# A change to a kernel

A Trainium2 kernel in Tile for eight cores. Each change is traced through the code before it is run; then its result is given, and at the end why.

## The inputs

From the reference program:

~~~python
kernel_name = 'mk_xattn_seq_d2_seqx_r2_ca45b9'
~~~

The reference program's inputs, by name, type and shape, before any split over the cores:

~~~text
x: bfloat16 [8, 512, 512]
ctx_1024: bfloat16 [8, 512, 512]
L0_xattn_Wq: bfloat16 [512, 512]
L0_xattn_Wk: bfloat16 [512, 512]
L0_xattn_Wv: bfloat16 [512, 512]
L1_xattn_gq: bfloat16 [512]
L1_xattn_bq: bfloat16 [512]
L1_xattn_gkv: bfloat16 [512]
L1_xattn_bkv: bfloat16 [512]
L1_xattn_Wq: bfloat16 [512, 512]
L1_xattn_Wkv: bfloat16 [512, 1024]
L1_xattn_Wproj: bfloat16 [512, 512]
L1_xattn_bproj: bfloat16 [512]
L1_xattn_gm: bfloat16 [512]
L1_xattn_bm: bfloat16 [512]
L1_xattn_W1: bfloat16 [512, 2048]
L1_xattn_b1: bfloat16 [2048]
L1_xattn_W2: bfloat16 [2048, 512]
L1_xattn_b2: bfloat16 [512]
~~~

## The kernel

This version passes the check below.

~~~python
import concourse.bass as bass
from concourse import mybir
from concourse.libnrt import (
    PhysicalAddress,
    get_dma_mask_from_physical,
    logical_to_physical_core_id,
)
from concourse.masks import make_identity
BF = mybir.dt.bfloat16
F32 = mybir.dt.float32
I32 = mybir.dt.int32
ACT = mybir.ActivationFunctionType
ALU = mybir.AluOpType
P = 128
D = 512
HID = 2048
SCALE = 32.0 ** -0.5
EPS = 1e-5
GROUP = [list(range(8))]
def input_shard_spec():
    return {}
def kernel(tc, ins, outs):
    nc = tc.nc
    x, ctx = ins["x"], ins["ctx_1024"]
    w0 = [ins["L0_xattn_Wq"], ins["L0_xattn_Wk"], ins["L0_xattn_Wv"]]
    out = outs[0]
    pid = nc.sync.partition_id()
    hf = pid % 2
    g0 = pid // 2
    V, S, T, G = nc.vector, nc.scalar, nc.tensor, nc.gpsimd
    with (
        tc.sbuf_pool(name="const", bufs=1) as cp,
        tc.sbuf_pool(name="work", bufs=1) as wp,
        tc.psum_pool(name="ps_s", bufs=2) as ps_s,
        tc.psum_pool(name="ps_a", bufs=2) as ps_a,
        tc.psum_pool(name="ps_g", bufs=2) as ps_g,
    ):
        ctx0 = cp.tile([P, 4, D], BF, tag="A", name="ctx0")
        c0v = ctx[0].rearrange("(t p) d -> p t d", p=P)
        S.dma_start(ctx0[:, 0:2], c0v[:, 0:2])
        S.dma_start(ctx0[:, 2:4], c0v[:, 2:4])
        vecs = cp.tile([40, P], BF, name="vecs")
        order = ["gkv", "bkv", "gq", "bq", "gm", "bm", "b1"]
        for i, n in enumerate(order):
            v = ins["L1_xattn_" + n]
            r = v.shape[0] // P
            S.dma_start(vecs[4 * i:4 * i + r, :], v.rearrange("(r p) -> r p", p=P))
        S.preload_act_table_set("natural_log_exp_and_others")
        w0t = cp.tile([P, 3, D], BF, name="w0t")
        x0h = cp.tile([P, 2, D], BF, name="x0h")
        for i in (1, 0):
            nc.sync.dma_start(w0t[:, i, :], w0[i][bass.ds(g0 * P, P), :])
        nc.sync.dma_start(x0h[:], x[0, bass.ds(hf * 256, 256), :].rearrange("(t p) d -> p t d", p=P))
        nc.sync.dma_start(w0t[:, 2, :], w0[2][bass.ds(g0 * P, P), :])
        yc = cp.tile([P, 4, D], BF, tag="C", name="yc")
        nc.sync.dma_start(yc[:], ctx[bass.ds(pid, 1), :, :].rearrange("a (t p) d -> p (a t) d", p=P))
        wkv = cp.tile([P, 4, 2 * D], BF, name="wkv")
        nc.sync.dma_start(wkv[:], ins["L1_xattn_Wkv"].rearrange("(k p) c -> p k c", p=P))
        xo = cp.tile([P, 4, D], BF, name="xo")
        nc.sync.dma_start(xo[:], x[bass.ds(pid, 1), :, :].rearrange("a (t p) d -> p (a t) d", p=P))
        wq = cp.tile([P, 4, D], BF, name="wq")
        nc.sync.dma_start(wq[:], ins["L1_xattn_Wq"].rearrange("(k p) c -> p k c", p=P))
        wpr = cp.tile([P, 4, D], BF, name="wpr")
        nc.sync.dma_start(wpr[:], ins["L1_xattn_Wproj"].rearrange("(k p) c -> p k c", p=P))
        w1 = cp.tile([P, 4, HID], BF, name="w1")
        nc.sync.dma_start(w1[:], ins["L1_xattn_W1"].rearrange("(k p) c -> p k c", p=P))
        w2 = cp.tile([P, 16, D], BF, name="w2")
        nc.sync.dma_start(w2[:], ins["L1_xattn_W2"].rearrange("(k p) c -> p k c", p=P))
        ident = cp.tile([P, P], BF, name="ident")
        make_identity(nc, ident[:])
        bprb = cp.tile([P, D], BF, name="bprb")
        G.dma_start(bprb[:], ins["L1_xattn_bproj"][None, :].to_broadcast([P, D]))
        b2b = cp.tile([P, D], BF, name="b2b")
        G.dma_start(b2b[:], ins["L1_xattn_b2"][None, :].to_broadcast([P, D]))
        epsc = cp.tile([P, 1], F32, name="epsc")
        V.memset(epsc[:], EPS)
        v0 = cp.tile([P, 4, 4, 33], BF, name="v0")
        V.memset(v0[:, :, :, 32:33], 1.0)
        v1 = cp.tile([P, 4, 16, 33], BF, name="v1")
        V.memset(v1[:, :, :, 32:33], 1.0)
        cols = cp.tile([P, 40], F32, name="cols")
        def col(n, k):
            i = order.index(n) * 4 + k
            return cols[:, i:i + 1]
        def transposes(pt, src, nt, k):
            for t in range(nt):
                T.transpose(pt[:, t, :], src[:, t, k * P:(k + 1) * P], ident[:])
        class Unit:
            def __init__(self, kT, qT, vaug, hbase, dst, oT, nm):
                self.kT, self.qT, self.vaug, self.hbase, self.dst, self.oT, self.nm = kT, qT, vaug, hbase, dst, oT, nm
                self.pbs = {}
                self.av = None
            def scores(self, hp, kp):
                s = ps_s.tile([P, 2, 2, 256], F32, tag="s", name="s" + self.nm)
                for k2 in range(2):
                    kc = kp * 2 + k2
                    for j in range(2):
                        r = 32 * (hp * 2 + j)
                        T.matmul(s[:, j, k2, :], self.kT[r:r + 32, kc * P:(kc + 1) * P], self.qT[r:r + 32, :],
                                 start=True, stop=True, tile_position=(r, 0))
                pb = wp.tile([P, 2, 2, 256], BF, tag="p", name="p" + self.nm, bufs=6)
                S.activation(pb[:], s[:], ACT.Exp, scale=SCALE)
                self.pbs[hp, kp] = pb
            def values(self, hp):
                if self.av is None:
                    self.av = ps_a.tile([P, 2, 4, 33], F32, tag="av", name="av" + self.nm)
                for j in range(2):
                    h = hp * 2 + j
                    for qc in range(2):
                        for kc in range(4):
                            T.matmul(self.av[:, qc, h, :], self.pbs[hp, kc // 2][:, j, kc % 2, qc * P:(qc + 1) * P],
                                     self.vaug[:, kc, self.hbase + h, :], start=kc == 0, stop=kc == 3)
            def normalize(self):
                av = self.av
                rs = wp.tile([P, 2, 4, 1], F32, tag="rs", name="rs" + self.nm, bufs=2)
                V.reciprocal(rs[:], av[:, :, :, 32:33])
                V.tensor_tensor(self.dst.rearrange("p q (h d) -> p q h d", d=32), av[:, :, :, 0:32],
                                rs[:].to_broadcast([P, 2, 4, 32]), ALU.mult)
            def to_oT(self):
                pt = ps_a.tile([P, 2, P], BF, tag="av", name="pto")
                transposes(pt, self.dst, 2, 0)
                V.tensor_copy(self.oT, pt[:].rearrange("p t q -> p (t q)"))
        def ln_stats(srcs, newton):
            n = len(srcs)
            st = wp.tile([P, n, 6], F32, tag="lnst%d" % n, name="st", bufs=2)
            mv = wp.tile([P, n, 2], F32, tag="lnmv%d" % n, name="mv", bufs=2)
            rstd = wp.tile([P, n], F32, tag="lnrs%d" % n, name="rstd", bufs=2)
            for t in range(n):
                V.bn_stats(st[:, t, :], srcs[t])
                V.bn_aggr(mv[:, t, :], st[:, t, :])
            if newton:
                va = wp.tile([P, n], F32, tag="lnva", name="va")
                V.tensor_scalar(va[:], mv[:, :, 1], EPS, None, ALU.add)
                sh = wp.tile([P, n], I32, tag="lnsh", name="sh")
                V.tensor_scalar(sh[:], va[:].bitcast(I32), 1, None, ALU.logical_shift_right)
                yv = wp.tile([P, n], F32, tag="lny", name="yv")
                V.tensor_scalar(yv[:].bitcast(I32), sh[:], -1.0, float(0x5F3759DF), ALU.mult, ALU.add)
                for it in range(3):
                    t1 = wp.tile([P, n], F32, tag="lnt1", name="t1", bufs=2)
                    V.tensor_tensor(t1[:], yv[:], yv[:], ALU.mult)
                    t2 = wp.tile([P, n], F32, tag="lnt2", name="t2", bufs=2)
                    V.scalar_tensor_tensor(t2[:], t1[:], -0.5, va[:], ALU.mult, ALU.mult)
                    ynew = rstd if it == 2 else wp.tile([P, n], F32, tag="lnyn", name="ynew", bufs=2)
                    V.scalar_tensor_tensor(ynew[:], t2[:], 1.5, yv[:], ALU.add, ALU.mult)
                    yv = ynew
            else:
                lv = wp.tile([P, n], F32, tag="lnlv", name="lv", bufs=2)
                S.activation(lv[:], mv[:, :, 1], ACT.Ln, bias=epsc[:])
                S.activation(rstd[:], lv[:], ACT.Exp, scale=-0.5)
            return mv, rstd
        def ln_apply(dst, src, mv, rstd, t):
            V.tensor_scalar(dst, src, mv[:, t, 0:1], rstd[:, t:t + 1], ALU.subtract, ALU.mult)
        def to_features(k2, dst, src, half, gname, bname, nm):
            pt = ps_g.tile([P, 2, 2, P], BF, tag="g", name="ptf" + nm)
            for kk in range(2):
                for t in range(2):
                    k = 2 * k2 + kk
                    T.transpose(pt[:, kk, t, :], src[:, 2 * half + t, k * P:(k + 1) * P], ident[:])
            for kk in range(2):
                k = 2 * k2 + kk
                V.tensor_scalar(dst[:, k, :], pt[:, kk].rearrange("p t q -> p (t q)"), col(gname, k),
                                col(bname, k), ALU.mult, ALU.add)
        manual = tc.manual_schedule(engines={mybir.EngineType.PE})
        manual.__enter__()
        ctx0T = cp.tile([P, 4, D], BF, tag="B", name="ctx0T")
        for k in range(4):
            pt = ps_g.tile([P, 4, P], BF, tag="g", name="pt")
            transposes(pt, ctx0, 4, k)
            (V.tensor_copy if k % 2 == 0 else S.copy)(ctx0T[:, k, :], pt[:].rearrange("p t q -> p (t q)"))
        w0T = cp.tile([P, 3, 4, P], BF, name="w0T")
        def w0_transpose(i, eng):
            pt = ps_g.tile([P, 4, P], BF, tag="g", name="ptw")
            for k in range(4):
                T.transpose(pt[:, k, :], w0t[:, i, k * P:(k + 1) * P], ident[:])
            eng(w0T[:, i], pt[:])
        w0_transpose(1, S.copy)
        w0_transpose(0, V.tensor_copy)
        x0T = cp.tile([P, 4, 256], BF, name="x0T")
        kT0 = cp.tile([P, D], BF, name="kT0")
        pk = ps_g.tile([P, D], F32, tag="g", name="pk")
        for k in range(4):
            T.matmul(pk[:], w0T[:, 1, k, :], ctx0T[:, k, :], start=k == 0, stop=k == 3)
        S.copy(kT0[:], pk[:])
        for k2 in range(2):
            pt = ps_g.tile([P, 2, 2, P], BF, tag="g", name="ptx")
            for kk in range(2):
                for t in range(2):
                    T.transpose(pt[:, kk, t, :], x0h[:, t, (2 * k2 + kk) * P:(2 * k2 + kk + 1) * P], ident[:])
            V.tensor_copy(x0T[:, 2 * k2:2 * k2 + 2, :], pt[:].rearrange("p k t q -> p k (t q)"))
        qT0 = cp.tile([P, 256], BF, name="qT0")
        pq = ps_g.tile([P, 256], F32, tag="g", name="pq")
        for k in range(4):
            T.matmul(pq[:], w0T[:, 0, k, :], x0T[:, k, :], start=k == 0, stop=k == 3)
        V.tensor_copy(qT0[:], pq[:])
        att = cp.tile([P, 2, P], BF, name="att")
        u0 = Unit(kT0, qT0, v0, 0, att[:], None, "0")
        u0.scores(0, 0)
        u0.scores(0, 1)
        w0_transpose(2, V.tensor_copy)
        pv = ps_g.tile([P, 4, P], F32, tag="g", name="pv")
        for kc in range(4):
            for k in range(4):
                T.matmul(pv[:, kc, :], ctx0T[:, k, kc * P:(kc + 1) * P], w0T[:, 2, k, :], start=k == 0, stop=k == 3)
        V.tensor_copy(v0[:, :, :, 0:32], pv[:].rearrange("p c (h d) -> p c h d", d=32))
        u0.scores(1, 0)
        u0.scores(1, 1)
        u0.values(0)
        u0.values(1)
        u0.normalize()
        attA = cp.tile([P, 8, 256], BF, name="attA")
        with tc.collective(replica_groups=GROUP, shared_outs=[attA[:]], sems=1) as cc:
            (recv,) = cc.sems
            inc = cc.remote_dma_broadcast_einops(attA[:], att[:].rearrange("p a b -> p (a b)"), remote_sem=recv,
                                                 repeat="R p f -> S p R f")
            cc.wait_inc(recv, inc, acquire=[attA[:]])
        pcol = ps_g.tile([P, 40], BF, tag="g", name="pcol")
        T.transpose(pcol[:], vecs[:], ident[:40, :40])
        V.tensor_copy(cols[:], pcol[:])
        yn = cp.tile([P, 4, D], BF, tag="Dd", name="yn")
        mv, rstd = ln_stats([yc[:, t, :] for t in range(4)], False)
        for t in range(4):
            ln_apply(yn[:, t, :], yc[:, t, :], mv, rstd, t)
        ynT = cp.tile([P, 4, D], BF, name="ynT")
        for k in range(4):
            pt = ps_g.tile([P, 4, P], BF, tag="g", name="pty")
            transposes(pt, yn, 4, k)
            V.tensor_scalar(ynT[:, k, :], pt[:].rearrange("p t q -> p (t q)"), col("gkv", k), col("bkv", k),
                            ALU.mult, ALU.add)
        kT = cp.tile([P, 4, D], BF, name="kT")
        def keys(g):
            pk1 = ps_g.tile([P, D], F32, tag="g", name="pk1")
            for k in range(4):
                T.matmul(pk1[:], wkv[:, k, g * P:(g + 1) * P], ynT[:, k, :], start=k == 0, stop=k == 3)
            V.tensor_copy(kT[:, g, :], pk1[:])
        def vals(g):
            pv1 = ps_g.tile([P, 4, P], F32, tag="g", name="pv1")
            for kc in range(4):
                for k in range(4):
                    T.matmul(pv1[:, kc, :], ynT[:, k, kc * P:(kc + 1) * P], wkv[:, k, D + g * P:D + (g + 1) * P],
                             start=k == 0, stop=k == 3)
            V.tensor_copy(v1[:, :, 4 * g:4 * g + 4, 0:32], pv1[:].rearrange("p c (h d) -> p c h d", d=32))
        for g in range(3):
            keys(g)
            vals(g)
        x1 = cp.tile([P, 4, D], BF, name="x1")
        xn = cp.tile([P, 4, D], BF, name="xn")
        xqT = cp.tile([P, 2, 4, 256], BF, name="xqT")
        qT = cp.tile([P, 2, 4, 256], BF, name="qT")
        av5 = attA[:].rearrange("p (g h) (q d) -> p g h q d", h=2, q=2)
        for half in range(2):
            for q in range(2):
                t = 2 * half + q
                V.tensor_tensor(x1[:, t, :].rearrange("p (g d) -> p g d", g=4),
                                xo[:, t, :].rearrange("p (g d) -> p g d", g=4),
                                av5[:, :, half, q, :], ALU.add)
            mv, rstd = ln_stats([x1[:, t, :] for t in (2 * half, 2 * half + 1)], False)
            for q in range(2):
                t = 2 * half + q
                ln_apply(xn[:, t, :], x1[:, t, :], mv, rstd, q)
        def queries(half, g):
            pq1 = ps_g.tile([P, 256], F32, tag="g", name="pq1")
            for k in range(4):
                T.matmul(pq1[:], wq[:, k, g * P:(g + 1) * P], xqT[:, half, k, :], start=k == 0, stop=k == 3)
            V.tensor_copy(qT[:, half, g, :], pq1[:])
        def q_features(half, k2):
            to_features(k2, xqT[:, half], xn, half, "gq", "bq", "q")
        o = cp.tile([P, 4, D], BF, tag="A", name="o")
        oT = cp.tile([P, 2, 4, 256], BF, name="oT")
        x1b = cp.tile([P, 4, D], BF, name="x1b")
        for t in range(4):
            G.tensor_tensor(x1b[:, t, :], x1[:, t, :], bprb[:], ALU.add)
        x2 = cp.tile([P, 4, D], BF, tag="Dd", name="x2")
        x2b = cp.tile([P, 4, D], BF, name="x2b")
        xm = cp.tile([P, 4, D], BF, tag="B", name="xm")
        xmT = cp.tile([P, 2, 4, 256], BF, name="xmT")
        h = cp.tile([P, 2, 16, 256], BF, name="h")
        y = cp.tile([P, 4, D], BF, tag="C", name="y")
        def proj(half, q):
            t = 2 * half + q
            pp = ps_g.tile([P, D], F32, tag="g", name="pp")
            for g in range(4):
                T.matmul(pp[:], oT[:, half, g, q * P:(q + 1) * P], wpr[:, g, :], start=g == 0, stop=g == 3)
            V.tensor_tensor(x2[:, t, :], pp[:], x1b[:, t, :], ALU.add)
            G.tensor_tensor(x2b[:, t, :], x2[:, t, :], b2b[:], ALU.add)
        def norm2(half):
            mv, rstd = ln_stats([x2[:, t, :] for t in (2 * half, 2 * half + 1)], half == 1)
            for q in range(2):
                t = 2 * half + q
                ln_apply(xm[:, t, :], x2[:, t, :], mv, rstd, q)
        def m_features(half, k2):
            to_features(k2, xmT[:, half], xm, half, "gm", "bm", "m")
        def mlp1(half, c):
            ph = ps_g.tile([P, 256], F32, tag="g", name="ph")
            for k in range(4):
                T.matmul(ph[:], w1[:, k, c * P:(c + 1) * P], xmT[:, half, k, :], start=k == 0, stop=k == 3)
            if half == 0:
                V.tensor_scalar(h[:, 0, c, :], ph[:], col("b1", c), None, ALU.add)
            else:
                S.activation(h[:, 1, c, :], ph[:], ACT.Gelu, bias=col("b1", c))
        def mlp2(half, q):
            t = 2 * half + q
            py = ps_g.tile([P, D], F32, tag="g", name="py")
            for c in range(16):
                T.matmul(py[:], h[:, half, c, q * P:(q + 1) * P], w2[:, c, :], start=c == 0, stop=c == 15)
            V.tensor_tensor(y[:, t, :], py[:], x2b[:, t, :], ALU.add)
        q_features(0, 0)
        q_features(0, 1)
        queries(0, 0)
        fill = {}
        def at(step, f, *a):
            fill.setdefault(step, []).append((f, a))
        at(0, queries, 0, 1)
        at(1, queries, 0, 2)
        at(2, keys, 3)
        at(3, vals, 3)
        at(4, queries, 0, 3)
        at(6, q_features, 1, 0)
        at(7, q_features, 1, 1)
        for g in range(4):
            at(8 + g, queries, 1, g)
        at(19, proj, 0, 0)
        at(20, proj, 0, 1)
        at(20, norm2, 0)
        at(24, m_features, 0, 0)
        at(24, m_features, 0, 1)
        for c in range(8):
            at(25 + c, mlp1, 0, c)
        units = []
        for half in range(2):
            for g in range(4):
                units.append(Unit(kT[:, g, :], qT[:, half, g, :], v1, 4 * g,
                                  o[:, 2 * half:2 * half + 2, g * P:(g + 1) * P], oT[:, half, g, :], "1"))
        for step in range(36):
            u, r = divmod(step, 4)
            hp, kp = divmod(r, 2)
            if u < 8:
                units[u].scores(hp, kp)
            if step >= 3 and step % 2 == 1:
                pu, pr = divmod(step - 3, 4)
                if pu < 8:
                    units[pu].values(pr // 2)
                    if pr // 2:
                        units[pu].normalize()
            if step >= 6 and (step - 6) % 4 == 0:
                pu = (step - 6) // 4
                if pu < 8:
                    units[pu].to_oT()
            for f, a in fill.get(step, []):
                f(*a)
        units[7].to_oT()
        for c in range(8, 16):
            mlp1(0, c)
        for c4 in range(4):
            S.activation(h[:, 0, 4 * c4:4 * c4 + 4, :], h[:, 0, 4 * c4:4 * c4 + 4, :], ACT.Gelu)
        proj(1, 0)
        proj(1, 1)
        norm2(1)
        mlp2(0, 0)
        mlp2(0, 1)
        m_features(1, 0)
        m_features(1, 1)
        for c in range(16):
            mlp1(1, c)
        mlp2(1, 0)
        mlp2(1, 1)
        manual.__exit__(None, None, None)
        yA = cp.tile([P, 4, 8, D], BF, name="yA")
        G.memset(yA[:], 0.0)
        with tc.collective(replica_groups=GROUP, shared_outs=[yA[:]], sems=4) as cc:
            for arm in tc.SwitchCoreId([mybir.EngineType.Pool, mybir.EngineType.SP], n=128):
                lg = arm.logical
                rank = lg % 8
                if rank:
                    root = logical_to_physical_core_id(lg - rank, arm.node_id_4, trn_type="TRN2")
                    pa = PhysicalAddress.from_phys(root, node_id=arm.node_id_4)
                    mask = get_dma_mask_from_physical(arm.pa.phys, root)
                    for t in range(4):
                        cc.remote_dma(yA[:, t, rank, :], y[:, t, :], remote_sem=cc.sems[t], pid=pa.pnc,
                                      routing_id=pa.rid, dma_engine_mask=mask)
                else:
                    cc.wait_entry_barrier(synchronizes=[yA[:]])
                    for t in range(4):
                        inc = 0
                        for r in range(1, 8):
                            src = logical_to_physical_core_id(lg + r, arm.node_id_4, trn_type="TRN2")
                            inc += bin(get_dma_mask_from_physical(src, arm.pa.phys)).count("1")
                        nc.sync.dma_start(out[0, t * P:(t + 1) * P, :], y[:, t, :])
                        cc.wait_inc(cc.sems[t], inc, acquire=[yA[:, t]])
                        nc.sync.dma_start(out[1:8, t * P:(t + 1) * P, :].rearrange("r p d -> p r d"), yA[:, t, 1:8])
~~~

## The check

Each version is built for the chip and then run in the instruction-level simulator with its race detector on. The run must end, and the outputs must be finite and agree with the reference within bounds. A version can fail by a data race, a semaphore race, a deadlock, NaN or inf, wrong values, a read of memory that it has not written, or a refusal by the build. The simulator fills memory that was never written with NaN and refuses most reads of bytes that still belong to an earlier tile. Tile gives a tile its slot at its first write; tiles of one tag take their slots in the order in which the code first writes them, while other ready work may be reordered; a deadlock over slots is found when the kernel is built. The race detector takes semaphore waits and drains, with what follows from them, as order. Queue order serves between TensorE's matmuls and transposes, except in the row-tile case below; on another engine it does not order a compute instruction's write after an earlier compute instruction's read, whatever the distance. It also counts as data races, when nothing orders them, two engines on one PSUM bank and 32-partition quadrant, reads included; two matmuls from different row tiles of one tiling mode into one bank and quadrant; and two Pool instructions in which different Q7 cores both read or both write the same 16 partitions, the cores being counted from each operand's start partition. A wait on an engine's compute instruction covers its earlier compute instructions. Most reads of SBUF or PSUM bytes last written under another tensor's name are refused, padding included.

## Change 1, to the kernel above

~~~diff
--- before.py
+++ after.py
@@ -31,7 +31,7 @@
     with (
         tc.sbuf_pool(name="const", bufs=1) as cp,
         tc.sbuf_pool(name="work", bufs=1) as wp,
-        tc.psum_pool(name="ps_s", bufs=2) as ps_s,
+        tc.psum_pool(name="ps_s", bufs=1) as ps_s,
         tc.psum_pool(name="ps_a", bufs=2) as ps_a,
         tc.psum_pool(name="ps_g", bufs=2) as ps_g,
     ):
@@ -39,12 +39,6 @@
         c0v = ctx[0].rearrange("(t p) d -> p t d", p=P)
         S.dma_start(ctx0[:, 0:2], c0v[:, 0:2])
         S.dma_start(ctx0[:, 2:4], c0v[:, 2:4])
-        vecs = cp.tile([40, P], BF, name="vecs")
-        order = ["gkv", "bkv", "gq", "bq", "gm", "bm", "b1"]
-        for i, n in enumerate(order):
-            v = ins["L1_xattn_" + n]
-            r = v.shape[0] // P
-            S.dma_start(vecs[4 * i:4 * i + r, :], v.rearrange("(r p) -> r p", p=P))
         S.preload_act_table_set("natural_log_exp_and_others")
         w0t = cp.tile([P, 3, D], BF, name="w0t")
         x0h = cp.tile([P, 2, D], BF, name="x0h")
@@ -63,11 +57,15 @@
         wpr = cp.tile([P, 4, D], BF, name="wpr")
         nc.sync.dma_start(wpr[:], ins["L1_xattn_Wproj"].rearrange("(k p) c -> p k c", p=P))
         w1 = cp.tile([P, 4, HID], BF, name="w1")
-        nc.sync.dma_start(w1[:], ins["L1_xattn_W1"].rearrange("(k p) c -> p k c", p=P))
         w2 = cp.tile([P, 16, D], BF, name="w2")
-        nc.sync.dma_start(w2[:], ins["L1_xattn_W2"].rearrange("(k p) c -> p k c", p=P))
         ident = cp.tile([P, P], BF, name="ident")
         make_identity(nc, ident[:])
+        vecs = cp.tile([40, P], BF, name="vecs")
+        order = ["gkv", "bkv", "gq", "bq", "gm", "bm", "b1"]
+        for i, n in enumerate(order):
+            v = ins["L1_xattn_" + n]
+            r = v.shape[0] // P
+            G.dma_start(vecs[4 * i:4 * i + r, :], v.rearrange("(r p) -> r p", p=P))
         bprb = cp.tile([P, D], BF, name="bprb")
         G.dma_start(bprb[:], ins["L1_xattn_bproj"][None, :].to_broadcast([P, D]))
         b2b = cp.tile([P, D], BF, name="b2b")
@@ -85,30 +83,30 @@
         def transposes(pt, src, nt, k):
             for t in range(nt):
                 T.transpose(pt[:, t, :], src[:, t, k * P:(k + 1) * P], ident[:])
+        s_all = ps_s.tile([P, 4, 2, 256], F32, name="s_all")
         class Unit:
+            par = 0
             def __init__(self, kT, qT, vaug, hbase, dst, oT, nm):
                 self.kT, self.qT, self.vaug, self.hbase, self.dst, self.oT, self.nm = kT, qT, vaug, hbase, dst, oT, nm
                 self.pbs = {}
                 self.av = None
-            def scores(self, hp, kp):
-                s = ps_s.tile([P, 2, 2, 256], F32, tag="s", name="s" + self.nm)
-                for k2 in range(2):
-                    kc = kp * 2 + k2
-                    for j in range(2):
-                        r = 32 * (hp * 2 + j)
-                        T.matmul(s[:, j, k2, :], self.kT[r:r + 32, kc * P:(kc + 1) * P], self.qT[r:r + 32, :],
-                                 start=True, stop=True, tile_position=(r, 0))
-                pb = wp.tile([P, 2, 2, 256], BF, tag="p", name="p" + self.nm, bufs=6)
-                S.activation(pb[:], s[:], ACT.Exp, scale=SCALE)
-                self.pbs[hp, kp] = pb
+            def scores(self, kc):
+                s = s_all[:, :, Unit.par, :]
+                Unit.par ^= 1
+                for j in range(4):
+                    r = 32 * j
+                    T.matmul(s[:, j, :], self.kT[r:r + 32, kc * P:(kc + 1) * P], self.qT[r:r + 32, :],
+                             start=True, stop=True, tile_position=(r, 0))
+                pb = wp.tile([P, 4, 256], BF, tag="p", name="p" + self.nm, bufs=8)
+                S.activation(pb[:], s, ACT.Exp, scale=SCALE)
+                self.pbs[kc] = pb
             def values(self, hp):
                 if self.av is None:
                     self.av = ps_a.tile([P, 2, 4, 33], F32, tag="av", name="av" + self.nm)
-                for j in range(2):
-                    h = hp * 2 + j
+                for h in (2 * hp, 2 * hp + 1):
                     for qc in range(2):
                         for kc in range(4):
-                            T.matmul(self.av[:, qc, h, :], self.pbs[hp, kc // 2][:, j, kc % 2, qc * P:(qc + 1) * P],
+                            T.matmul(self.av[:, qc, h, :], self.pbs[kc][:, h, qc * P:(qc + 1) * P],
                                      self.vaug[:, kc, self.hbase + h, :], start=kc == 0, stop=kc == 3)
             def normalize(self):
                 av = self.av
@@ -120,17 +118,23 @@
                 pt = ps_a.tile([P, 2, P], BF, tag="av", name="pto")
                 transposes(pt, self.dst, 2, 0)
                 V.tensor_copy(self.oT, pt[:].rearrange("p t q -> p (t q)"))
-        def ln_stats(srcs, newton):
-            n = len(srcs)
-            st = wp.tile([P, n, 6], F32, tag="lnst%d" % n, name="st", bufs=2)
-            mv = wp.tile([P, n, 2], F32, tag="lnmv%d" % n, name="mv", bufs=2)
-            rstd = wp.tile([P, n], F32, tag="lnrs%d" % n, name="rstd", bufs=2)
-            for t in range(n):
-                V.bn_stats(st[:, t, :], srcs[t])
-                V.bn_aggr(mv[:, t, :], st[:, t, :])
-            if newton:
+        class Norm:
+            def __init__(self, n):
+                self.n = n
+                self.st = wp.tile([P, n, 6], F32, tag="lnst%d" % n, name="st", bufs=2)
+                self.mv = wp.tile([P, n, 2], F32, tag="lnmv%d" % n, name="mv", bufs=2)
+                self.rstd = wp.tile([P, n], F32, tag="lnrs%d" % n, name="rstd", bufs=2)
+            def stats(self, i, src):
+                V.bn_stats(self.st[:, i, :], src)
+                V.bn_aggr(self.mv[:, i, :], self.st[:, i, :])
+            def finish_act(self):
+                lv = wp.tile([P, self.n], F32, tag="lnlv", name="lv", bufs=2)
+                S.activation(lv[:], self.mv[:, :, 1], ACT.Ln, bias=epsc[:])
+                S.activation(self.rstd[:], lv[:], ACT.Exp, scale=-0.5)
+            def finish_newton(self):
+                n = self.n
                 va = wp.tile([P, n], F32, tag="lnva", name="va")
-                V.tensor_scalar(va[:], mv[:, :, 1], EPS, None, ALU.add)
+                V.tensor_scalar(va[:], self.mv[:, :, 1], EPS, None, ALU.add)
                 sh = wp.tile([P, n], I32, tag="lnsh", name="sh")
                 V.tensor_scalar(sh[:], va[:].bitcast(I32), 1, None, ALU.logical_shift_right)
                 yv = wp.tile([P, n], F32, tag="lny", name="yv")
@@ -140,17 +144,22 @@
                     V.tensor_tensor(t1[:], yv[:], yv[:], ALU.mult)
                     t2 = wp.tile([P, n], F32, tag="lnt2", name="t2", bufs=2)
                     V.scalar_tensor_tensor(t2[:], t1[:], -0.5, va[:], ALU.mult, ALU.mult)
-                    ynew = rstd if it == 2 else wp.tile([P, n], F32, tag="lnyn", name="ynew", bufs=2)
+                    ynew = self.rstd if it == 2 else wp.tile([P, n], F32, tag="lnyn", name="ynew", bufs=2)
                     V.scalar_tensor_tensor(ynew[:], t2[:], 1.5, yv[:], ALU.add, ALU.mult)
                     yv = ynew
+            def apply(self, i, dst, src):
+                V.tensor_scalar(dst, src, self.mv[:, i, 0:1], self.rstd[:, i:i + 1], ALU.subtract, ALU.mult)
+            def shift(self):
+                self.nb = wp.tile([P, self.n], F32, tag="lnnb", name="nb", bufs=2)
+                V.scalar_tensor_tensor(self.nb[:], self.mv[:, :, 0], -1.0, self.rstd[:], ALU.mult, ALU.mult)
+            def apply_act(self, i, dst, src):
+                S.activation(dst, src, ACT.Identity, scale=self.rstd[:, i:i + 1], bias=self.nb[:, i:i + 1])
+        def scale_shift(eng, dst, src, gname, bname, k):
+            if eng is V:
+                V.tensor_scalar(dst, src, col(gname, k), col(bname, k), ALU.mult, ALU.add)
             else:
-                lv = wp.tile([P, n], F32, tag="lnlv", name="lv", bufs=2)
-                S.activation(lv[:], mv[:, :, 1], ACT.Ln, bias=epsc[:])
-                S.activation(rstd[:], lv[:], ACT.Exp, scale=-0.5)
-            return mv, rstd
-        def ln_apply(dst, src, mv, rstd, t):
-            V.tensor_scalar(dst, src, mv[:, t, 0:1], rstd[:, t:t + 1], ALU.subtract, ALU.mult)
-        def to_features(k2, dst, src, half, gname, bname, nm):
+                S.activation(dst, src, ACT.Identity, scale=col(gname, k), bias=col(bname, k))
+        def to_features(k2, dst, src, half, gname, bname, nm, engs):
             pt = ps_g.tile([P, 2, 2, P], BF, tag="g", name="ptf" + nm)
             for kk in range(2):
                 for t in range(2):
@@ -158,9 +167,9 @@
                     T.transpose(pt[:, kk, t, :], src[:, 2 * half + t, k * P:(k + 1) * P], ident[:])
             for kk in range(2):
                 k = 2 * k2 + kk
-                V.tensor_scalar(dst[:, k, :], pt[:, kk].rearrange("p t q -> p (t q)"), col(gname, k),
-                                col(bname, k), ALU.mult, ALU.add)
-        manual = tc.manual_schedule(engines={mybir.EngineType.PE})
+                scale_shift(engs[kk], dst[:, k, :], pt[:, kk].rearrange("p t q -> p (t q)"), gname, bname, k)
+        ET = mybir.EngineType
+        manual = tc.manual_schedule(engines={ET.PE, ET.DVE, ET.Activation})
         manual.__enter__()
         ctx0T = cp.tile([P, 4, D], BF, tag="B", name="ctx0T")
         for k in range(4):
@@ -194,16 +203,26 @@
         V.tensor_copy(qT0[:], pq[:])
         att = cp.tile([P, 2, P], BF, name="att")
         u0 = Unit(kT0, qT0, v0, 0, att[:], None, "0")
-        u0.scores(0, 0)
-        u0.scores(0, 1)
+        nkv = Norm(4)
+        u0.scores(0)
+        nkv.stats(0, yc[:, 0, :])
+        u0.scores(1)
         w0_transpose(2, V.tensor_copy)
+        nkv.stats(1, yc[:, 1, :])
         pv = ps_g.tile([P, 4, P], F32, tag="g", name="pv")
         for kc in range(4):
             for k in range(4):
                 T.matmul(pv[:, kc, :], ctx0T[:, k, kc * P:(kc + 1) * P], w0T[:, 2, k, :], start=k == 0, stop=k == 3)
         V.tensor_copy(v0[:, :, :, 0:32], pv[:].rearrange("p c (h d) -> p c h d", d=32))
-        u0.scores(1, 0)
-        u0.scores(1, 1)
+        u0.scores(2)
+        u0.scores(3)
+        nkv.stats(2, yc[:, 2, :])
+        nkv.stats(3, yc[:, 3, :])
+        nkv.finish_act()
+        nkv.shift()
+        pcol = ps_g.tile([P, 40], BF, tag="g", name="pcol")
+        T.transpose(pcol[:], vecs[:], ident[:40, :40])
+        V.tensor_copy(cols[:], pcol[:])
         u0.values(0)
         u0.values(1)
         u0.normalize()
@@ -213,57 +232,63 @@
             inc = cc.remote_dma_broadcast_einops(attA[:], att[:].rearrange("p a b -> p (a b)"), remote_sem=recv,
                                                  repeat="R p f -> S p R f")
             cc.wait_inc(recv, inc, acquire=[attA[:]])
-        pcol = ps_g.tile([P, 40], BF, tag="g", name="pcol")
-        T.transpose(pcol[:], vecs[:], ident[:40, :40])
-        V.tensor_copy(cols[:], pcol[:])
         yn = cp.tile([P, 4, D], BF, tag="Dd", name="yn")
-        mv, rstd = ln_stats([yc[:, t, :] for t in range(4)], False)
         for t in range(4):
-            ln_apply(yn[:, t, :], yc[:, t, :], mv, rstd, t)
+            if t % 2:
+                nkv.apply(t, yn[:, t, :], yc[:, t, :])
+            else:
+                nkv.apply_act(t, yn[:, t, :], yc[:, t, :])
         ynT = cp.tile([P, 4, D], BF, name="ynT")
         for k in range(4):
             pt = ps_g.tile([P, 4, P], BF, tag="g", name="pty")
             transposes(pt, yn, 4, k)
-            V.tensor_scalar(ynT[:, k, :], pt[:].rearrange("p t q -> p (t q)"), col("gkv", k), col("bkv", k),
-                            ALU.mult, ALU.add)
+            scale_shift((V, S)[k % 2], ynT[:, k, :], pt[:].rearrange("p t q -> p (t q)"), "gkv", "bkv", k)
         kT = cp.tile([P, 4, D], BF, name="kT")
-        def keys(g):
+        def keys(g, eng):
             pk1 = ps_g.tile([P, D], F32, tag="g", name="pk1")
             for k in range(4):
                 T.matmul(pk1[:], wkv[:, k, g * P:(g + 1) * P], ynT[:, k, :], start=k == 0, stop=k == 3)
-            V.tensor_copy(kT[:, g, :], pk1[:])
-        def vals(g):
+            eng(kT[:, g, :], pk1[:])
+        def vals(g, eng):
             pv1 = ps_g.tile([P, 4, P], F32, tag="g", name="pv1")
             for kc in range(4):
                 for k in range(4):
                     T.matmul(pv1[:, kc, :], ynT[:, k, kc * P:(kc + 1) * P], wkv[:, k, D + g * P:D + (g + 1) * P],
                              start=k == 0, stop=k == 3)
-            V.tensor_copy(v1[:, :, 4 * g:4 * g + 4, 0:32], pv1[:].rearrange("p c (h d) -> p c h d", d=32))
+            eng(v1[:, :, 4 * g:4 * g + 4, 0:32], pv1[:].rearrange("p c (h d) -> p c h d", d=32))
         for g in range(3):
-            keys(g)
-            vals(g)
+            keys(g, S.copy)
+            vals(g, S.copy)
         x1 = cp.tile([P, 4, D], BF, name="x1")
         xn = cp.tile([P, 4, D], BF, name="xn")
         xqT = cp.tile([P, 2, 4, 256], BF, name="xqT")
         qT = cp.tile([P, 2, 4, 256], BF, name="qT")
         av5 = attA[:].rearrange("p (g h) (q d) -> p g h q d", h=2, q=2)
-        for half in range(2):
+        def residual(half):
+            n = Norm(2)
             for q in range(2):
                 t = 2 * half + q
                 V.tensor_tensor(x1[:, t, :].rearrange("p (g d) -> p g d", g=4),
                                 xo[:, t, :].rearrange("p (g d) -> p g d", g=4),
                                 av5[:, :, half, q, :], ALU.add)
-            mv, rstd = ln_stats([x1[:, t, :] for t in (2 * half, 2 * half + 1)], False)
-            for q in range(2):
-                t = 2 * half + q
-                ln_apply(xn[:, t, :], x1[:, t, :], mv, rstd, q)
+                n.stats(q, x1[:, t, :])
+            n.finish_act()
+            return n
         def queries(half, g):
             pq1 = ps_g.tile([P, 256], F32, tag="g", name="pq1")
             for k in range(4):
                 T.matmul(pq1[:], wq[:, k, g * P:(g + 1) * P], xqT[:, half, k, :], start=k == 0, stop=k == 3)
             V.tensor_copy(qT[:, half, g, :], pq1[:])
-        def q_features(half, k2):
-            to_features(k2, xqT[:, half], xn, half, "gq", "bq", "q")
+        def q_features(half, k2, engs):
+            to_features(k2, xqT[:, half], xn, half, "gq", "bq", "q", engs)
+        nq = residual(0)
+        nq.apply(0, xn[:, 0, :], x1[:, 0, :])
+        nq.shift()
+        nq.apply_act(1, xn[:, 1, :], x1[:, 1, :])
+        V.tensor_copy(w1[0:1, 0, 0:1], x1[0:1, 1, 0:1])
+        V.tensor_copy(w2[0:1, 0, 0:1], x1[0:1, 1, 0:1])
+        nc.sync.dma_start(w1[:], ins["L1_xattn_W1"].rearrange("(k p) c -> p k c", p=P))
+        nc.sync.dma_start(w2[:], ins["L1_xattn_W2"].rearrange("(k p) c -> p k c", p=P))
         o = cp.tile([P, 4, D], BF, tag="A", name="o")
         oT = cp.tile([P, 2, 4, 256], BF, name="oT")
         x1b = cp.tile([P, 4, D], BF, name="x1b")
@@ -282,13 +307,8 @@
                 T.matmul(pp[:], oT[:, half, g, q * P:(q + 1) * P], wpr[:, g, :], start=g == 0, stop=g == 3)
             V.tensor_tensor(x2[:, t, :], pp[:], x1b[:, t, :], ALU.add)
             G.tensor_tensor(x2b[:, t, :], x2[:, t, :], b2b[:], ALU.add)
-        def norm2(half):
-            mv, rstd = ln_stats([x2[:, t, :] for t in (2 * half, 2 * half + 1)], half == 1)
-            for q in range(2):
-                t = 2 * half + q
-                ln_apply(xm[:, t, :], x2[:, t, :], mv, rstd, q)
         def m_features(half, k2):
-            to_features(k2, xmT[:, half], xm, half, "gm", "bm", "m")
+            to_features(k2, xmT[:, half], xm, half, "gm", "bm", "m", (V, V))
         def mlp1(half, c):
             ph = ps_g.tile([P, 256], F32, tag="g", name="ph")
             for k in range(4):
@@ -297,64 +317,88 @@
                 V.tensor_scalar(h[:, 0, c, :], ph[:], col("b1", c), None, ALU.add)
             else:
                 S.activation(h[:, 1, c, :], ph[:], ACT.Gelu, bias=col("b1", c))
-        def mlp2(half, q):
+        def mlp2(half, q, c0=0, c1=D):
             t = 2 * half + q
             py = ps_g.tile([P, D], F32, tag="g", name="py")
             for c in range(16):
-                T.matmul(py[:], h[:, half, c, q * P:(q + 1) * P], w2[:, c, :], start=c == 0, stop=c == 15)
-            V.tensor_tensor(y[:, t, :], py[:], x2b[:, t, :], ALU.add)
-        q_features(0, 0)
-        q_features(0, 1)
+                T.matmul(py[:, c0:c1], h[:, half, c, q * P:(q + 1) * P], w2[:, c, c0:c1], start=c == 0, stop=c == 15)
+            V.tensor_tensor(y[:, t, c0:c1], py[:, c0:c1], x2b[:, t, c0:c1], ALU.add)
+        q_features(0, 0, (V, S))
+        q_features(0, 1, (V, S))
         queries(0, 0)
         fill = {}
+        norms = {}
         def at(step, f, *a):
             fill.setdefault(step, []).append((f, a))
+        def norm_q1():
+            n = residual(1)
+            n.apply(0, xn[:, 2, :], x1[:, 2, :])
+            n.apply(1, xn[:, 3, :], x1[:, 3, :])
+        def norm2_stats(half):
+            norms[half] = n = Norm(2)
+            for q in range(2):
+                n.stats(q, x2[:, 2 * half + q, :])
+        def norm2_apply(half, newton):
+            n = norms[half]
+            if newton:
+                n.finish_newton()
+            else:
+                n.finish_act()
+            for q in range(2):
+                n.apply(q, xm[:, 2 * half + q, :], x2[:, 2 * half + q, :])
         at(0, queries, 0, 1)
-        at(1, queries, 0, 2)
-        at(2, keys, 3)
-        at(3, vals, 3)
-        at(4, queries, 0, 3)
-        at(6, q_features, 1, 0)
-        at(7, q_features, 1, 1)
+        at(1, keys, 3, V.tensor_copy)
+        at(2, queries, 0, 2)
+        at(3, queries, 0, 3)
+        at(3, norm_q1)
+        at(4, vals, 3, V.tensor_copy)
+        at(7, q_features, 1, 0, (V, V))
+        at(8, q_features, 1, 1, (V, V))
         for g in range(4):
-            at(8 + g, queries, 1, g)
-        at(19, proj, 0, 0)
-        at(20, proj, 0, 1)
-        at(20, norm2, 0)
-        at(24, m_features, 0, 0)
-        at(24, m_features, 0, 1)
-        for c in range(8):
-            at(25 + c, mlp1, 0, c)
+            at(9 + g, queries, 1, g)
+        at(20, proj, 0, 0)
+        at(21, proj, 0, 1)
+        at(21, norm2_stats, 0)
+        at(23, norm2_apply, 0, False)
+        at(25, m_features, 0, 0)
+        at(25, m_features, 0, 1)
+        for c in range(9):
+            at(26 + c, mlp1, 0, c)
         units = []
         for half in range(2):
             for g in range(4):
                 units.append(Unit(kT[:, g, :], qT[:, half, g, :], v1, 4 * g,
                                   o[:, 2 * half:2 * half + 2, g * P:(g + 1) * P], oT[:, half, g, :], "1"))
-        for step in range(36):
+        for step in range(33):
             u, r = divmod(step, 4)
-            hp, kp = divmod(r, 2)
             if u < 8:
-                units[u].scores(hp, kp)
-            if step >= 3 and step % 2 == 1:
-                pu, pr = divmod(step - 3, 4)
-                if pu < 8:
-                    units[pu].values(pr // 2)
-                    if pr // 2:
-                        units[pu].normalize()
-            if step >= 6 and (step - 6) % 4 == 0:
-                pu = (step - 6) // 4
-                if pu < 8:
-                    units[pu].to_oT()
+                units[u].scores(r)
+            if r == 1 and 0 <= u - 1 < 8:
+                units[u - 1].values(0)
+            if r == 2 and 0 <= u - 1 < 8:
+                units[u - 1].values(1)
+                units[u - 1].normalize()
+            if r == 0 and 0 <= u - 2 < 8:
+                units[u - 2].to_oT()
             for f, a in fill.get(step, []):
                 f(*a)
-        units[7].to_oT()
-        for c in range(8, 16):
+        u = units[7]
+        u.values(0)
+        u.values(1)
+        u.normalize()
+        for c4 in range(2):
+            S.activation(h[:, 0, 4 * c4:4 * c4 + 4, :], h[:, 0, 4 * c4:4 * c4 + 4, :], ACT.Gelu)
+        for c in range(9, 13):
             mlp1(0, c)
-        for c4 in range(4):
-            S.activation(h[:, 0, 4 * c4:4 * c4 + 4, :], h[:, 0, 4 * c4:4 * c4 + 4, :], ACT.Gelu)
+        S.activation(h[:, 0, 8:12, :], h[:, 0, 8:12, :], ACT.Gelu)
+        u.to_oT()
         proj(1, 0)
         proj(1, 1)
-        norm2(1)
+        norm2_stats(1)
+        for c in range(13, 16):
+            mlp1(0, c)
+        S.activation(h[:, 0, 12:16, :], h[:, 0, 12:16, :], ACT.Gelu)
+        norm2_apply(1, True)
         mlp2(0, 0)
         mlp2(0, 1)
         m_features(1, 0)
@@ -362,28 +406,30 @@
         for c in range(16):
             mlp1(1, c)
         mlp2(1, 0)
-        mlp2(1, 1)
+        mlp2(1, 1, 0, 256)
+        mlp2(1, 1, 256, 512)
         manual.__exit__(None, None, None)
         yA = cp.tile([P, 4, 8, D], BF, name="yA")
-        G.memset(yA[:], 0.0)
-        with tc.collective(replica_groups=GROUP, shared_outs=[yA[:]], sems=4) as cc:
-            for arm in tc.SwitchCoreId([mybir.EngineType.Pool, mybir.EngineType.SP], n=128):
+        pieces = [(0, 0, D), (1, 0, D), (2, 0, D), (3, 0, 256), (3, 256, D)]
+        with tc.collective(replica_groups=GROUP, shared_outs=[yA[:]], sems=len(pieces)) as cc:
+            for arm in tc.SwitchCoreId([ET.Pool, ET.SP], n=128):
                 lg = arm.logical
                 rank = lg % 8
                 if rank:
                     root = logical_to_physical_core_id(lg - rank, arm.node_id_4, trn_type="TRN2")
                     pa = PhysicalAddress.from_phys(root, node_id=arm.node_id_4)
                     mask = get_dma_mask_from_physical(arm.pa.phys, root)
-                    for t in range(4):
-                        cc.remote_dma(yA[:, t, rank, :], y[:, t, :], remote_sem=cc.sems[t], pid=pa.pnc,
+                    for i, (t, a, b) in enumerate(pieces):
+                        cc.remote_dma(yA[:, t, rank, a:b], y[:, t, a:b], remote_sem=cc.sems[i], pid=pa.pnc,
                                       routing_id=pa.rid, dma_engine_mask=mask)
                 else:
                     cc.wait_entry_barrier(synchronizes=[yA[:]])
-                    for t in range(4):
-                        inc = 0
-                        for r in range(1, 8):
-                            src = logical_to_physical_core_id(lg + r, arm.node_id_4, trn_type="TRN2")
-                            inc += bin(get_dma_mask_from_physical(src, arm.pa.phys)).count("1")
-                        nc.sync.dma_start(out[0, t * P:(t + 1) * P, :], y[:, t, :])
-                        cc.wait_inc(cc.sems[t], inc, acquire=[yA[:, t]])
-                        nc.sync.dma_start(out[1:8, t * P:(t + 1) * P, :].rearrange("r p d -> p r d"), yA[:, t, 1:8])
+                    inc = 0
+                    for r in range(1, 8):
+                        src = logical_to_physical_core_id(lg + r, arm.node_id_4, trn_type="TRN2")
+                        inc += bin(get_dma_mask_from_physical(src, arm.pa.phys)).count("1")
+                    for i, (t, a, b) in enumerate(pieces):
+                        nc.sync.dma_start(out[0, t * P:(t + 1) * P, a:b], y[:, t, a:b])
+                        cc.wait_inc(cc.sems[i], inc, acquire=[yA[:, t, 1:8, a:b]])
+                        nc.sync.dma_start(out[1:8, t * P:(t + 1) * P, a:b].rearrange("r p d -> p r d"),
+                                          yA[:, t, 1:8, a:b])
~~~

### Trace

1. Hunks in order. `ps_s` goes from two buffers to one. The `vecs` loads move from the Scalar queue to the Pool queue, after `make_identity`. The `w1`/`w2` loads leave the opening batch of loads on the sync queue. `scores` now takes one `kc`, four row tiles and the shared `s_all` with `par`; tag `p` goes to 8 buffers. `ln_stats`/`ln_apply` become class `Norm`, with new tag `lnnb`. `scale_shift` may run on Scalar. The manual schedule covers PE, DVE and Activation. `pcol` and the first norm move ahead of the first collective. The residual loop over both halves becomes `residual(half)`: half 0 at once, half 1 through `norm_q1` at step 3. One-element copies into `w1`/`w2` precede their DMAs. The fill table is renumbered, and `mlp2` takes column limits. The `yA` memset goes, and the final collective has five pieces.

2. PSUM space. `s_all` is `[P, 4, 2, 256]` F32, so 4*2*256*4 = 8192 B, four banks. `ps_a` has two slots of one bank (2*4*33*4 = 1056 B) and `ps_g` two of one bank (512*4 = 2048 B). That makes 4+2+2 = 8, exactly the eight banks that exist.

3. Do two row tiles meet in one bank? The step over `j` in `s_all` is 2*256*4 = 2048 B, one bank. With `r = 32 * j`, row tile 0 writes bank 0, 32 bank 1, 64 bank 2 and 96 bank 3, for either `par`. No two row tiles share a bank. The `start=True` of `par` 1 clears the bank's bits (the Trainium skill's PSUM page gives the 2 KiB zero region), but `par` 0 was a single finished matmul, so its data stay.

4. Can PE write `par` 1 in bank j while Scalar's Exp reads `par` 0 there? Both accesses are to one tensor, `s_all`, and Tile serializes a same-bank pair of two engines within a tensor. The matmul waits for the Exp, which costs overlap only.

5. Tag `p`, 8 slots of 4*256*2 = 2048 B. Unit u fills four at steps 4u to 4u+3. At step 4u+6 unit u+1 has three more before `values(1)`, so seven are live; step 4u+7 needs an eighth, and unit u's are freed by then. For u=7, steps 28 to 31 write, and its values follow the loop. The `u0` tiles are freed at `u0.values(1)`. No cycle.

6. Other slots in manual order. `av` of unit u lives from step 4u+5 to 4u+6, and `pto` at 4u+8. Each `g` tile is evacuated where it is made. Tags A, B, C and Dd pass from `ctx0`, `ctx0T`, `yc`, `yn` to `o`, `xm`, `y`, `x2`, whose first writes come after the last reads. `lnst2`/`lnmv2`/`lnrs2` serve `nq`, the half-1 norm, then `norms[0]` and `norms[1]`, two slots each, with earlier users finished. No deadlock shows.

7. SBUF growth is two `p` slots, 4096 B, plus small norm tiles. The const tiles come to about 184132 B, and `p` to 16384 B, so about 200.5 kB and small tiles against about 208 KiB. The margin is above 5 KiB.

8. `vecs`: `order` gives offsets 0, 4, ..., 20 with four rows each, and `b1` has 2048/128 = 16 rows at 24 to 39. All 40 rows are written before `T.transpose(pcol[:], vecs[:], ...)`. `cols` is written before its first use in `scale_shift`.

9. New operands. `apply_act` computes x*rstd + nb with nb = -mean*rstd, matching the Vector form; `[P,1]` scale and bias are legal on Scalar. In `shift`, `mv` and `rstd` are written earlier by `stats` and `finish_act`. Both `nkv` and `nq` call `shift` before `apply_act`.

10. `V.tensor_copy(w1[0:1, 0, 0:1], x1[0:1, 1, 0:1])`: is row block 1 of `x1` written? `residual(0)` writes t = 0 and 1, so yes. The DMA then overwrites the element, a write after a write that Tile tracks.

11. Who writes `x1[:, 2]` and `x1[:, 3]`, and who reads them first? Before, `for half in range(2)` wrote all four. Now `nq = residual(0)` writes `t = 2 * half + q` = 0, 1 only. Half 1 is written by `norm_q1`, called from `at(3, norm_q1)` inside `for step in range(33)`.

12. Between these stand untouched lines: `for t in range(4):` / `G.tensor_tensor(x1b[:, t, :], x1[:, t, :], bprb[:], ALU.add)`. The hunk ending at the `x1b` tile and the next one, at old 282 and new 307, leave twelve lines unchanged, and this loop is among them. It is traced before step 0. At t=0 and 1 the read follows `residual(0)`. At t=2 it reads `x1[:, 2, :]`, and at t=3 `x1[:, 3, :]`, which nothing has written yet.

13. Could the scheduler move these Pool reads after `residual(1)`? Dependencies come from the access history in code order. There the read precedes the write, so the edge is write after read: `residual(1)` on Vector waits for the Pool read. Reordering cannot reverse that, so this is no race. `x1` has its slot from `residual(0)`, and its tag has no other tile, so the bytes are never-written ones, filled with NaN. `x1b[:, 2:4]` would carry that to `x2`, `y` and every core's output through `proj(1, q)`.

14. Remaining places. Half-1 `x1` is ready before `q_features` at steps 7 and 8. `vals(3)` at step 4 and `keys(3)` at step 1 precede unit 3 (scores from step 12). `mlp1` covers c 0 to 8 in steps 26 to 32... nine calls need 26 to 34, yet the loop ends at 32.

15. That last point needs closing: `range(9)` gives steps 26, ..., 34, and `range(33)` runs to 32, so c = 7 and 8 at steps 33 and 34 never run. The Gelu over `h[:, 0, 4:8, :]` then reads c = 7 unwritten, and the one over `8:12` reads c = 8 unwritten. This is a second unwritten read, later in the program than step 12's.

16. `yA`: columns 1 to 7 are written by the peers and read after `wait_inc` per piece; column 0 is not read. `attA` likewise has no memset. The pieces and `sems=len(pieces)` agree at five.

17. Weighing. Two faults are certain on every schedule: the Pool read of `x1[:, 2:4]` ahead of `residual(1)`, and the skipped `mlp1(0, 7)` and `mlp1(0, 8)`. The first is met first. Both are reads of bytes that nothing has written; NaN in the outputs would be their consequence. The forecast is a failure by a read of never-written memory, with NaN as the nearest alternative description.

Verdict before the run: it reads memory that it has not written, or goes out of bounds (chance of passing: 2 in 100).

### Result

The version read memory that it had not written, or went out of bounds.

~~~text
concourse.bass_interp.WorkerFailure: Worker process crashed during simulation: 1 (exit code 1), 2 (exit code 1), 3 (exit code 1), 4 (exit code 1), 5 (exit code 1), 6 (exit code 1), 7 (exit code 1), 8 (exit code 1)
Worker 1 raised RuntimeError: Attempt to read data for sbuf tensor x1_438 (id: 44) accessed memory that's uninitialized
(The other workers' errors are in this exception's `raised`, and on stderr.)
~~~

## Trying a fix

Step 12 found this fault: the uninitialized sbuf tensor x1_438 (id 44) that worker 1 reports is `x1`, whose blocks 2 and 3 the `x1b` adds read before `residual(1)`. Those adds belong in `norm_q1`. The `mlp1` calls lost by step 15 are restored too.

~~~diff
--- before.py
+++ after.py
@@ -293,5 +293,5 @@
         oT = cp.tile([P, 2, 4, 256], BF, name="oT")
         x1b = cp.tile([P, 4, D], BF, name="x1b")
-        for t in range(4):
+        for t in range(2):
             G.tensor_tensor(x1b[:, t, :], x1[:, t, :], bprb[:], ALU.add)
         x2 = cp.tile([P, 4, D], BF, tag="Dd", name="x2")
@@ -335,4 +335,6 @@
             n.apply(0, xn[:, 2, :], x1[:, 2, :])
             n.apply(1, xn[:, 3, :], x1[:, 3, :])
+            for t in (2, 3):
+                G.tensor_tensor(x1b[:, t, :], x1[:, t, :], bprb[:], ALU.add)
         def norm2_stats(half):
             norms[half] = n = Norm(2)
@@ -363,5 +365,5 @@
         at(25, m_features, 0, 0)
         at(25, m_features, 0, 1)
-        for c in range(9):
+        for c in range(7):
             at(26 + c, mlp1, 0, c)
         units = []
@@ -385,6 +387,8 @@
         u = units[7]
         u.values(0)
+        mlp1(0, 7)
         u.values(1)
         u.normalize()
+        mlp1(0, 8)
         for c4 in range(2):
             S.activation(h[:, 0, 4 * c4:4 * c4 + 4, :], h[:, 0, 4 * c4:4 * c4 + 4, :], ACT.Gelu)
~~~

Every block of `x1` is now written before its Pool add, and `proj(1, q)` comes long after step 3. All sixteen chunks of `h` for half 0 are written before their Gelu, while `values` of unit 7 still runs once. No tag or larger tile is added, so the space totals stand. The remaining risk is in parts the run never reached: the shared `s_all` banks and the final collective without the `yA` memset. Chance of passing: 84 in 100.

The patched version passed the check.

The patched version passed, which bears out both repairs together: the reads of `x1` and the missing `mlp1` calls. The patched version was not run on a chip, and no hunk was tested alone. The patch cures both faults. It gives up little of the change: two `x1b` adds move into `norm_q1`, and chunks 7 and 8 of `mlp1` run after the step loop, between the parts of unit 7's closing work.

## Why change 1 failed

The deciding rule is that most reads of never-written memory are refused, the Pool add's of `x1` among them; it comes from the check and the message. Dependencies follow code order, so a write that stands later in the code can only wait for such a read. Before the change, the full loop over both halves stood ahead of the Pool adds and protected them.

The same rule covers the second fault: a step entry that the loop never reaches runs nothing, so the in-place Gelu would have read chunks 7 and 8 of `h` unwritten. Before the change, `range(8)` from step 25 ended at 32, inside `range(36)`.

A chip would be harmed too: by the code, `x1b` would take stale bytes, and `proj(1, q)` adds them into `x2` (not run).

The trace in hindsight. Steps 11 to 13 decided it, and they hold.

Step 14 is false in "c 0 to 8 in steps 26 to 32": nine calls need 26 to 34, as the step itself and step 15 correct.

The second fault is real in the code, but the printed message does not name it. The pass of the patched version also bears out the trace's findings of no slot deadlock, of enough space, and of a final collective that does not need the `yA` memset.

To carry over. When a loop that fills a whole tile is split and one part is deferred into a step table, check each unchanged reader between the two places for the blocks it reads, and check that every step number in the table is one the loop reaches.
